# A change to a kernel

A Trainium2 kernel in raw Bass. Each change is traced through the code before it is run; then its result is given, and at the end why.

## The inputs

The reference program's inputs, by name, type and shape:

~~~text
x: float32 [2, 512, 1024]
ctx_4096: float32 [2, 1024, 1024]
L0_attn_attn_qkvw: float32 [1024, 3072]
L0_attn_attn_qkvb: float32 [3072]
L0_attn_attn_ow: float32 [1024, 1024]
L0_attn_attn_ob: float32 [1024]
L0_xattn_x1_scale: float32 [1]
L0_xattn_x1_zp: float32 [1]
L0_xattn_x2_scale: float32 [1]
L0_xattn_x2_zp: float32 [1]
L0_ffn_W_base: float32 [1024, 1024]
L0_ffn_b_base: float32 [1024]
L0_ffn_W_router: float32 [8, 1024]
L0_ffn_A: float32 [8, 16, 1024]
L0_ffn_B: float32 [8, 1024, 16]
~~~

## The kernel

This version passes the check below. Parts that the changes do not touch are left out, as marked.

~~~python
import concourse.bass as bass
from concourse import mybir
from concourse.alu_op_type import AluOpType as ALU
from contextlib import ExitStack
def decoder_layer(nc, xT, x, wqkv, qkvb, ow, ob, ctx_in, scales, wbT, bb, art, bt, out):
    f32, f32r, bf16, u32 = mybir.dt.float32, mybir.dt.float32r, mybir.dt.bfloat16, mybir.dt.uint32
    ACT = mybir.ActivationFunctionType
    AX = mybir.AxisListType.X
    P = 128
    H = x.shape[1]
    TOK = x.shape[0]
    NB = ctx_in.shape[0]
    S = TOK // NB
    KT = H // P
    HD = 32
    HPG = P // HD
    G = H // P
    QT = S // P
    NS = HPG * QT
    UNITS = G * NB
    SM_SCALE = float(HD) ** -0.5
    NE = 8
    ER = art.shape[2] - NE
    R = ER // NE
    SCALING = 32.0 / R
    EPS = 1e-5
    QMAX = 255.0
    MAGIC = 1.5 * 2.0 ** 23
    PACK_HI2, PACK_LO, SHIFT = HD, 2 * HD, 3 * HD
    NT = TOK // P
    PACK_INC = 6 * 16
    es = ExitStack()
    with es:
        KB = 1024
        base = 16512
        def at(name, off, shape, dt):
            return nc.alloc_sbuf_tensor_at(name, shape, dt, offset=base + int(off * KB))
# ... lines 38 to 43 left out
        q_hi = at("q_hi", 100, [P, S], f32r)
        q_lo = at("q_lo", 102, [P, S], f32r)
        k_hi = at("k_hi", 104, [P, S], f32r)
# ... lines 47 to 60 left out
        bias = at("bias", 191.875, [P, G, 3], f32)
# ... lines 62 to 99 left out
        banks = [es.enter_context(nc.psum_tensor(f"bank{i}", [P, 512], f32)) for i in range(8)]
        PROJ0, PROJ1, ST0, CTX = 0, 1, 4, 6
        MAX = (2, 3, 7)
        def rows_bank(s):
            return PROJ1 if isinstance(s, int) and s == UNITS else PROJ0
        def recip_bank(s):
            if isinstance(s, int) and s >= UNITS:
                return PROJ1 if s == UNITS else MAX[2]
            return CTX
        def context_bank(u):
            return PROJ0 if isinstance(u, int) and u == UNITS - 2 else CTX
        ctx_d = nc.dram_tensor("ctx_scratch", [H, TOK], f32).ap()
        c2_d = nc.dram_tensor("c2_scratch", [NB * KT, P, H], bf16).ap()
        x2_d = nc.dram_tensor("x2_scratch", [TOK, H], f32).ap()
        r_d = nc.dram_tensor("r_scratch", [NS, P], f32).ap()
# ... lines 115 to 126 left out
        sem = {n: es.enter_context(nc.semaphore(n)) for n in names}
        big_in = [[es.enter_context(nc.semaphore(f"big_in{b}_{k}")) for k in range(KT)] for b in range(NB)]
        c2_in = [es.enter_context(nc.semaphore(f"c2_in{b}")) for b in range(NB)]
        wq_in = [es.enter_context(nc.semaphore(f"wq_in{half}")) for half in range(2)]
        w_first = [es.enter_context(nc.semaphore(f"w_first{n}")) for n in (1, 2)]
        by_parity = {n: [es.enter_context(nc.semaphore(f"{n}_{q}")) for q in range(2)]
                     for n in ("a_in", "xr_in", "x2_in", "x2_out", "o_out")}
        packed = [es.enter_context(nc.semaphore(f"packed{j}")) for j in range(HPG)]
        block = es.enter_context(nc.Block())
        def steps_of(eng, step):
            step(0, 0, 0)
            step(1, 1, 0)
            step(2, 0, 1)
            step(3, 1, 1)
            with eng.Fori(2, G - 1) as g:
                step(2 * g, 0, g)
                step(2 * g + 1, 1, g)
            for s in range(UNITS - 2, UNITS + 2):
                step(s, s % 2, s // 2)
        def stages(s):
            if not isinstance(s, int):
                return True, True, True
            return s < UNITS, 1 <= s <= UNITS, s >= 2
        def divides(s):
            return not isinstance(s, int) or s >= 3
        def score_slot(n):
            return 2 + (38 * n + 14) // 15
        def wait_alone(eng, semaphore, value):
            eng.wait_ge(semaphore, value)
            eng.sem_inc(sem["passed"], 1)
        def bank(i, lo=0, hi=512):
            return banks[i][:, lo:hi]
        @block.sync
        def _(sp):
            def load_x(b, k):
                sp.dma_start(big_raw[:, k, b * S:(b + 1) * S], xT[k * P:(k + 1) * P, b * S:(b + 1) * S]).then_inc(big_in[b][k], 16)
# ... lines 163 to 168 left out
            for k in range(1, KT):
                load_x(0, k)
            sp.dma_start(bias[:, :, :], qkvb).then_inc(sem["bias_in"], 16)
            for n in (1, 2):
                sp.dma_start(w_raw[:, n], wqkv[0, :, n]).then_inc(w_first[n - 1], 16)
# ... lines 174 to 178 left out
            def pack(s, par, j, which):
                rows = slice(j * HD, (j + 1) * HD)
                if which == "q":
                    parts = ((qp, 0, q_hi), (qp, PACK_HI2, q_lo), (qp, PACK_LO, q_hi))
                else:
                    parts = ((kp, 0, k_hi), (kp, PACK_HI2, k_hi), (kp, PACK_LO, k_lo))
                if not isinstance(s, int) or s >= 2:
                    sp.wait_ge(sem["st_mm"], NS * (s - 2) + QT * (j + 1))
                for dst, row, src in parts:
                    sp.dma_start(dst[row:row + HD, par, j, :].bitcast(f32), src[rows, :].bitcast(f32)).then_inc(packed[j], 16)
            def load_ow(h, projected):
                sp.wait_ge(sem["proj_done"], projected)
                for k in range(KT):
                    sp.dma_start(big_raw[:, k, h * S:(h + 1) * S], ow[k * P:(k + 1) * P, h * S:(h + 1) * S]).then_inc(big_in[h][k], 16)
            def load_c2(b):
                sp.wait_ge(sem["c2_out"], 16 * KT * (b + 1))
                sp.dma_start(c2[:, b], c2_d[b * KT:(b + 1) * KT].rearrange("k p n -> p k n")).then_inc(c2_in[b], 16)
            def store_context(u, q, gu):
                wait_alone(sp, sem["ctx_ok"], u + 1)
                sp.dma_start(ctx_d[bass.ds(gu * P, P), q * S:(q + 1) * S], ctxs[:, :]).then_inc(sem["ctx_out"], 16)
            def store_recip(u):
                wait_alone(sp, sem["r_row_ok"], u + 1)
                if not isinstance(u, int) or u >= 1:
                    wait_alone(sp, sem["r_in"], 16 * HPG * u)
                sp.dma_start(r_d, r_row[:, :]).then_inc(sem["r_out"], 16)
            def spread_recip(u):
                wait_alone(sp, sem["r_out"], 16 * (u + 1))
                if not isinstance(u, int) or u >= 1:
                    wait_alone(sp, sem["ctx_ok"], u)
                for j in range(HPG):
                    sp.dma_start(r_all[j * HD:(j + 1) * HD, :], r_heads[j:j + 1, :].to_broadcast([HD, S])).then_inc(sem["r_in"], 16)
            def step(s, par, g):
                proj, maxima, finish = stages(s)
                if proj:
                    if not isinstance(s, int) or s >= 1:
                        wait_alone(sp, sem["ctxq_ok"], s)
                    sp.dma_start(c_raw[:, :], ctx_tiles[bass.ds(s, 1)].rearrange("a p n -> (a p) n")).then_inc(sem["ctxq_in"], 16)
                if proj and par == 0 and (not isinstance(s, int) or s < UNITS - 2):
                    if isinstance(s, int) and s == 0:
                        sp.wait_ge(sem["wq_lo"], 2)
                    wait_alone(sp, sem["w_split"], 3 * (g + 1) - 1)
                    sp.dma_start(w_raw[:].rearrange("p a k c -> p (a k c)"), wq_v[bass.ds(g + 1, 1)].rearrange("a p n -> (a p) n")).then_inc(sem["w_in"], 16)
                if isinstance(s, int) and s == UNITS - 1:
                    load_ow(0, 3 * s)
# ... lines 223 to 244 left out
                if isinstance(s, int) and s == UNITS - 1:
                    sp.wait_ge(sem["proj_done"], 3 * UNITS)
                    load_c2(0)
                if proj:
# ... lines 249 to 252 left out
                if proj:
                    wait_alone(sp, sem["ctxq_ok"], s + 1)
                    sp.dma_start(c2_d[bass.ds(s, 1)].rearrange("a p n -> (a p) n"), c_q[:, :]).then_inc(sem["c2_out"], 16)
            step(0, 0, 0)
            step(1, 1, 0)
# ... lines 258 to 265 left out
            def load_tile(n, par, i):
                if not isinstance(n, int) or n >= 2:
                    wait_alone(sp, sem["cx_lo_ok"], n - 1)
                sp.dma_start(cx_raw[:, par], ctx_v[:, :, bass.ds(par * S + i * P, P)]).then_inc(by_parity["a_in"][par], 16)
            def load_residual(n, par, i):
                if not isinstance(n, int) or n >= 2:
                    wait_alone(sp, sem["r1_ok"], n - 1)
                sp.dma_start(xres[:, par, :], x[bass.ds(par * S + i * P, P), :]).then_inc(by_parity["xr_in"][par], 16)
            def store_x2(m, par, i):
                wait_alone(sp, sem["x2_ok"], m + 1)
                sp.dma_start(x2_d[bass.ds(par * S + i * P, P), :], qtmp[:, par, :]).then_inc(by_parity["x2_out"][par], 16)
            def load_first_tile(q):
                sp.dma_start(cx_raw[:, q, 0:KT - 1], ctx_v[:, 0:KT - 1, q * S:q * S + P]).then_inc(by_parity["a_in"][q], 16)
            def load_last_group(q):
                sp.wait_ge(sem["ctx_ok"], UNITS - 1 + q)
                sp.dma_start(cx_raw[:, q, KT - 1, :], ctxs[:, 0:P]).then_inc(sem["cx7_in"], 16)
            for j in range(HPG):
                sp.wait_ge(packed[j], PACK_INC * UNITS)
            sp.wait_ge(sem["ctx_out"], 16 * (UNITS - 3))
            load_first_tile(0)
# ... lines 286 to 301 left out
            def load_wb(k):
                sp.dma_start(wb_raw[:, bass.ds(k, 1), :].rearrange("p a n -> p (a n)"), wbT[bass.ds(k * P, P), :]).then_inc(sem["wb_in"], 16)
            load_wb(0)
            load_wb(1)
# ... lines 306 to 319 left out
            def load_x2(n, par, i):
                if not isinstance(n, int) or n >= 2:
                    sp.wait_ge(sem["xb_ok"], n - 1)
                    wait_alone(sp, sem["xt_mm"], n - 1)
                sp.dma_start(x2s[:, par, :], x2_d[bass.ds(par * S + i * P, P), :]).then_inc(by_parity["x2_in"][par], 16)
            for q in range(2):
                sp.wait_ge(by_parity["x2_out"][q], 16)
# ... lines 327 to 336 left out
            def store(n, par, i):
                wait_alone(sp, sem["o_ok"], n + 1)
                sp.dma_start(out[bass.ds(par * S + i * P, P), :], r3[:, par, :]).then_inc(by_parity["o_out"][par], 16)
            sp.wait_ge(by_parity["x2_out"][0], 32)
            load_x2(2, 0, 1)
# ... lines 342 to 361 left out
        def _(pe):
            def split_mm(dst, lhs, rhs, k, last_k, first=None):
                for n, (a, b) in enumerate(((0, 0), (0, 1), (1, 0))):
                    mm = nc.tensor.matmul(dst, lhs[a], rhs[b], start=(k == 0 and n == 0) if first is None else False,
                                          stop=(k == last_k and n == 2))
                return mm
            def step(s, par, g):
# ... lines 369 to 371 left out
                def transpose_v():
                    pe.wait_ge(sem["vT_ok"], s)
                    pe.wait_ge(sem["lo_ok"], 2 * s)
                    if not isinstance(s, int) or s >= 2:
                        pe.wait_ge(sem["m_ok"], s - 1)
                    if isinstance(s, int) and s == 1:
                        pe.wait_ge(sem["const_ok"], 1)
                    for t in range(QT):
                        mm = nc.tensor.transpose(bank(PROJ0, t * P, (t + 1) * P), vT[:, t * P:(t + 1) * P], ident[:, :])
                    mm.then_inc(sem["vt_mm"], 1)
                def project(n):
# ... lines 383 to 386 left out
                    elif k == 0:
                        pe.wait_ge(sem["w_split"], 3 * g + piece)
                        if piece == 0 and not first:
                            pe.wait_ge(sem["vT_ok"], s)
# ... lines 391 to 398 left out
                    if k == KT - 1:
                        mm.then_inc(sem["proj_done"], 1)
                def score(n):
                    j, t = n // QT, n % QT
                    if t == 0:
                        pe.wait_ge(packed[j], PACK_INC * s)
                    if n >= 3:
                        pe.wait_ge(sem["sum_ok"], NS * (s - 1) + n - 2)
                    elif n == 0 and (not isinstance(s, int) or s >= 2):
                        pe.wait_ge(sem["sum_ok"], NS * (s - 1))
                    nc.tensor.matmul(bank(MAX[n % 3]), qp[0:SHIFT, 1 - par, j, t * P:(t + 1) * P],
                                     kp[0:SHIFT, 1 - par, j, :], start=True, stop=True).then_inc(sem["max_mm"], 1)
                def maxima_to_rows():
                    pe.wait_ge(sem["rowmax"], NS * s)
                    if proj:
                        pe.wait_ge(sem["lo_ok"], 2 * s + 2)
                    nc.tensor.transpose(banks[rows_bank(s)][0:NS, 0:P], m_col[:, :], ident[:, :]).then_inc(sem["m_mm"], 1)
                def recip_to_rows():
                    pe.wait_ge(sem["r_ok"], s - 1)
                    if divides(s):
                        pe.wait_ge(sem["ctx_ok"], s - 2)
                    nc.tensor.transpose(banks[recip_bank(s)][0:NS, P:2 * P], r_col[:, :], ident[:, :]).then_inc(sem["r_mm"], 1)
                def score_t(n):
                    j, t = n // QT, n % QT
                    if n == 0:
                        pe.wait_ge(sem["shift_in"], 32 * (s - 1))
                        if isinstance(s, int) and s == 2:
                            pe.wait_ge(sem["plus_ok"], 1)
                    if n >= 2:
                        pe.wait_ge(sem["exp_ok"], NS * (s - 2) + n - 1)
                    nc.tensor.matmul(bank(ST0 + n % 2), kp[0:SHIFT + 2, par, j, t * P:(t + 1) * P],
                                     qp[0:SHIFT + 2, par, j, :], start=True, stop=True).then_inc(sem["st_mm"], 1)
# ... lines 431 to 465 left out
                if maxima:
                    transpose_v()
                if not proj:
                    last_steps()
                    return
                done = 0
                for q in range(3 * NS):
                    if proj and q % 2 == 0:
                        project(q // 2)
                    if maxima and done < NS and q == score_slot(done):
# ... lines 476 to 485 left out
            def column_sums(b, n):
                h, k = n // KT, n % KT
                mm = nc.tensor.matmul(bank(2 - 2 * b + h), onesb[:, :], c2[:, b, k, h * 512:(h + 1) * 512],
                                      start=(k == 0), stop=(k == KT - 1))
                if n == 2 * KT - 1:
                    mm.then_inc(sem["cs_mm"], 1)
            steps_of(pe, step)
            def out_project(n, par, h):
                if h == 0:
                    pe.wait_ge(sem["cx_lo_ok"], n + 1)
                    if not isinstance(n, int) or n >= 1:
                        pe.wait_ge(sem["r1_half"], n)
                    else:
                        pe.wait_ge(sem["corr_ok"], NB)
                elif not isinstance(n, int) or n >= 1:
                    pe.wait_ge(sem["r1_ok"], n)
                for k in range(KT):
# ... lines 503 to 506 left out
                    if h and k == KT // 2 and (not isinstance(n, int) or n >= 1):
                        transpose_c1(n - 1)
                    mm = split_mm(bank(h), (cx_hi[par][:, k, :], cx_lo[par][:, k, :]),
                                  (big_hi[:, k, h * 512:(h + 1) * 512], big_lo[:, k, h * 512:(h + 1) * 512]), k, KT - 1)
                mm.then_inc(sem["a_mm" if h else "a_half"], 1)
            def transpose_c1(m):
                pe.wait_ge(sem["c1_ok"], m + 1)
                if not isinstance(m, int) or m >= 1:
                    pe.wait_ge(sem["c1T_ok"], m)
                c1p = banks[4][:, :].bitcast(bf16)
                for k in range(KT):
                    mm = nc.tensor.transpose(c1p[:, k * P:(k + 1) * P], c1[:, k * P:(k + 1) * P], identb[:, :])
                mm.then_inc(sem["tr_mm"], 1)
            def context_product(m, par):
# ... lines 521 to 527 left out
                for h in range(2):
                    for k in range(KT):
                        mm = nc.tensor.matmul(bank(2 + h), c1T[:, par, k, :], c2[:, par, k, h * 512:(h + 1) * 512],
                                              start=(k == 0), stop=(k == KT - 1))
                mm.then_inc(sem["b_mm"], 1)
            def tail_step(n, par):
                out_project(n, par, 0)
                out_project(n, par, 1)
                if not isinstance(n, int) or n >= 1:
                    context_product(n - 1, 1 - par)
# ... lines 538 to 542 left out
            def transpose_x2(n, par, i):
                pe.wait_ge(by_parity["x2_in"][par], 16 * (i + 1))
                if not isinstance(n, int) or n >= 1:
                    pe.wait_ge(sem["xt_ok"], n)
                for k in range(KT):
                    mm = nc.tensor.transpose(bank(6 + k // 4, (k % 4) * P, (k % 4 + 1) * P), x2s[:, par, k * P:(k + 1) * P], ident[:, :])
                mm.then_inc(sem["xt_mm"], 1)
            def hidden(n):
                pe.wait_ge(sem["xt_ok"], n + 1)
                if isinstance(n, int) and n == 0:
                    pe.wait_ge(sem["art_in"], 16)
                    pe.wait_ge(sem["c1T_ok"], NT - 1)
                else:
                    pe.wait_ge(sem["hw_ok"], n)
                for k in range(KT):
                    mm = nc.tensor.matmul(banks[4][:, 0:ER + NE], x2T[:, k, :], art_sb[:, k, :], start=(k == 0), stop=(k == KT - 1))
                mm.then_inc(sem["h_mm"], 1)
            def base(n, par, h, more=True):
                if h == 0:
# ... lines 562 to 564 left out
                    elif n == 0:
                        pe.wait_ge(sem["r1_ok"], NT)
                    else:
                        pe.wait_ge(sem["t_ok"], NT)
                for k in range(KT):
                    if not more and k == 2:
                        experts(n, par, (0,))
                    if isinstance(n, int) and n == 0:
                        pe.wait_ge(sem["wb_lo_odd" if k % 2 else "wb_lo_even"], h * KT // 2 + k // 2 + 1)
                    split_mm(bank(2 * par + h), (x2T_hi[par][:, k, :], x2T_lo[par][:, k, :]),
                             (big_hi[:, k, h * 512:(h + 1) * 512], big_lo[:, k, h * 512:(h + 1) * 512]), k, -1)
            def transpose_hw(n):
                pe.wait_ge(sem["hw_ok"], n + 1)
                if not isinstance(n, int) or n >= 1:
                    pe.wait_ge(sem["hwtlo_ok"], n)
                    if isinstance(n, int) and n == 1:
                        pe.wait_ge(sem["kc_ok"], NT)
                else:
                    pe.wait_ge(sem["kc_ok"], NT - 1)
                nc.tensor.transpose(banks[5][:, 0:P], hw[:, :], ident[:, :]).then_inc(sem["hwt_mm"], 1)
            def experts(n, par, halves=(0, 1)):
                pe.wait_ge(sem["hwtlo_ok"], n + 1)
                if isinstance(n, int) and n == 0:
                    pe.wait_ge(sem["bt_ok"], 1)
                for h in halves:
                    cols = slice(h * 512, (h + 1) * 512)
                    mm = split_mm(bank(2 * par + h), (hwT_hi[:, :], hwT_lo[:, :]), (bt_hi[:, cols], bt_lo[:, cols]), 0, 0, first=False)
                mm.then_inc(sem["c_mm" if h else "c_half"], 1)
            def last_step(n, par, i, more):
                hidden(n)
                base(n, par, 0)
                if more:
                    transpose_x2(n + 1, 1 - par, i + par)
                transpose_hw(n)
                if isinstance(n, int) and n == 0:
                    transpose_c1(NT - 1)
                base(n, par, 1, more)
                experts(n, par, (0, 1) if more else (1,))
                if isinstance(n, int) and n == 0:
                    context_product(NT - 1, 1)
            transpose_x2(0, 0, 0)
            last_step(0, 0, 0, True)
            last_step(1, 1, 0, True)
            with pe.Fori(1, NT // 2 - 1) as i:
                last_step(2 * i, 0, i, True)
                last_step(2 * i + 1, 1, i, True)
            last_step(NT - 2, 0, NT // 2 - 1, True)
            last_step(NT - 1, 1, NT // 2 - 1, False)
        @block.scalar
        def _(act):
            def split_x(b, ks):
                cols = slice(b * S, (b + 1) * S)
                for k in ks:
                    act.wait_ge(big_in[b][k], 16)
                    nc.scalar.activation(big_hi[:, k, cols], big_raw[:, k, cols], ACT.Identity).then_inc(sem["x_hi_ok"], 1)
            split_x(0, range(KT))
            act.wait_ge(sem["scale_q"], 1)
            def round_ow(h, k):
                cols = slice(h * S, (h + 1) * S)
                act.wait_ge(big_in[h][k], 32)
                nc.scalar.activation(big_hi[:, k, cols], big_raw[:, k, cols], ACT.Identity).then_inc(sem["ow_hi"], 1)
            def step(s, par, g):
                proj, maxima, finish = stages(s)
                prev = not isinstance(s, int) or s >= 1
                def exp_scores(i):
                    j, t = i // QT, i % QT
                    act.wait_ge(sem["st_mm"], NS * (s - 2) + i + 1)
                    if i == 0 and (not isinstance(s, int) or s >= 3):
                        act.wait_ge(sem["pv_mm"], s - 2)
                    nc.scalar.activation(probs[:, j, t, :], bank(ST0 + i % 2), ACT.Exp).then_inc(sem["exp_ok"], 1)
                def exp_sum(n):
                    act.wait_ge(sem["rowmax"], NS * (s - 1) + n + 1)
                    nc.scalar.activation(bank(MAX[n % 3]), bank(MAX[n % 3]), ACT.Exp, bias=m_col[:, n:n + 1],
                                         accum_out=l_col[:, 1 - par, n:n + 1]).then_inc(sem["sum_ok"], 1)
                def round_piece(piece):
                    wait_alone(act, sem["proj_done"], 3 * s + piece + 1)
                    if prev:
                        for h in range(HPG):
                            wait_alone(act, packed[h], PACK_INC * s)
                    nc.scalar.activation((q_hi, k_hi)[piece][:, :], bank(PROJ1 if piece == 0 else PROJ0), ACT.Identity,
                                         bias=bias[:, bass.ds(g, 1), piece:piece + 1].rearrange("p a b -> p (a b)")).then_inc(sem["hi_ok"], 1)
                done = 0
                for q in range(3, 3 * NS + 3):
                    if finish and q % 3 == 0:
                        exp_scores(q // 3 - 1)
                    if maxima and done < NS and q == (score_slot(done) + 3 if proj else 3 * done + 3):
                        exp_sum(done)
                        done += 1
                    if proj and q in (16, 33):
                        round_piece(0 if q == 16 else 1)
                    if isinstance(s, int) and s == 0 and q in (16, 33):
                        split_x(1, range(5) if q == 16 else range(5, KT))
                    if isinstance(s, int) and s == UNITS - 1 and q % 3 == 0 and q // 3 > NS - KT:
                        round_ow(0, q // 3 - 1 - (NS - KT))
                    if isinstance(s, int) and s == UNITS + 1 and q == 21:
                        split_first_tile(0)
                    if isinstance(s, int) and s == UNITS + 1 and q == 39:
                        split_last_group(0)
                if proj:
                    act.wait_ge(sem["proj_done"], 3 * s + 3)
                    if prev:
                        wait_alone(act, sem["vt_mm"], s)
                    nc.scalar.activation(vT[:, :], bank(PROJ1), ACT.Identity,
                                         bias=bias[:, bass.ds(g, 1), 2:3].rearrange("p a b -> p (a b)")).then_inc(sem["vT_ok"], 1)
            step(0, 0, 0)
            step(1, 1, 0)
            step(2, 0, 1)
            step(3, 1, 1)
            with act.Fori(2, G - 1) as g:
                step(2 * g, 0, g)
                step(2 * g + 1, 1, g)
            step(UNITS - 2, 0, G - 1)
            step(UNITS - 1, 1, G - 1)
            step(UNITS, 0, G)
            def split_first_tile(q):
                act.wait_ge(sem["st_mm"], NS * (UNITS - 1 + q))
                act.wait_ge(by_parity["a_in"][q], 16)
                nc.scalar.activation(cx_hi[q][:, 0:KT - 1].rearrange("p k c -> p (k c)"),
                                     cx_raw[:, q, 0:KT - 1].rearrange("p k c -> p (k c)"), ACT.Identity).then_inc(sem["cx_hi_ok"], 1)
            def split_last_group(q):
                act.wait_ge(sem["cx7_in"], 16 * (q + 1))
                nc.scalar.activation(cx_hi[q][:, KT - 1, :], cx_raw[:, q, KT - 1, :], ACT.Identity).then_inc(sem["cx7_hi"], 1)
            step(UNITS + 1, 1, G)
            def split_cx(n, par, i):
                act.wait_ge(by_parity["a_in"][par], 16 * (i + 1))
                if not isinstance(n, int) or n >= 2:
                    act.wait_ge(sem["a_mm"], n - 1)
                nc.scalar.activation(cx_hi[par][:].rearrange("p k c -> p (k c)"), cx_raw[:, par].rearrange("p k c -> p (k c)"), ACT.Identity).then_inc(sem["cx_hi_ok"], 1)
            def copy_c1T(m, q):
                act.wait_ge(sem["tr_mm"], m + 1)
                nc.scalar.activation(c1T[:, q].rearrange("p k c -> p (k c)"), banks[4][:, :].bitcast(bf16), ACT.Copy).then_inc(sem["c1T_ok"], 1)
            def scale_product(m, q):
                act.wait_ge(sem["b_mm"], m + 1)
                act.wait_ge(sem["kc_ok"], m + 1)
                for h in range(2):
                    last = nc.scalar.activation(qtmp[:, q, h * 512:(h + 1) * 512], bank(2 + h), ACT.Identity,
                                                scale=sc[:, 5:6], bias=kcol[:, 1:2])
                last.then_inc(sem["t_ok"], 1)
            def normalise(row, dst, r, wait, done, n):
                act.wait_ge(sem[wait], n + 1)
                nc.scalar.activation(dst, r, ACT.Identity, scale=mv[:, row, 2:3], bias=mv[:, row, 3:4]).then_inc(sem[done], 1)
            def round_wb(h, k):
                cols = slice(h * 512, (h + 1) * 512)
                nc.scalar.activation(big_hi[:, k, cols], wb_raw[:, k, cols], ACT.Identity).then_inc(sem["wb_hi"], 1)
            def copy_x2T(n, par):
                act.wait_ge(sem["xt_mm"], n + 1)
                if not isinstance(n, int) or n >= 1:
                    act.wait_ge(sem["h_mm"], n)
                    act.wait_ge(sem["xtlo_ok"], n)
                for h in range(2):
                    mm = nc.scalar.activation(x2T[:, 4 * h:4 * h + 4, :].rearrange("p k c -> p (k c)"), bank(6 + h), ACT.Copy)
                mm.then_inc(sem["xt_ok"], 1)
            def exp_logits(n):
                act.wait_ge(sem["rv3"], n + 1)
                nc.scalar.activation(rt[:, 8:16], rt[:, 0:8], ACT.Exp, bias=rt[:, 16:17]).then_inc(sem["re_ok"], 1)
            def tail_step(n, par, i):
                prev = not isinstance(n, int) or n >= 1
                last = isinstance(n, int) and n == NT - 1
                if isinstance(n, int) and n == 0:
                    split_last_group(1)
                elif not last:
                    split_cx(n + 1, 1 - par, i + par)
                if prev:
                    copy_c1T(n - 1, 1 - par)
                if last:
# ... lines 730 to 736 left out
                if last:
                    copy_x2T(0, 0)
                if prev:
                    scale_product(n - 1, 1 - par)
                normalise(0, x1s[:, par, :], x1s[:, par, :], "nm1", "x1_ok", n)
                act.wait_ge(sem["x1_ok"], n + 1)
                if not isinstance(n, int) or n >= 2:
                    act.wait_ge(by_parity["x2_out"][par], 16 * i)
                nc.scalar.activation(qtmp[:, par, :], x1s[:, par, :], ACT.Identity, scale=sc[:, 4:5], bias=sc[:, 1:2]).then_inc(sem["qp1"], 1)
                if last:
                    for k in range(2, KT):
                        round_wb(1, k)
                if last:
                    exp_logits(0)
                if prev:
                    normalise(1, qtmp[:, 1 - par, :], x1s[:, 1 - par, :], "nm2", "x2_ok", n - 1)
            for k in range(KT):
# ... lines 754 to 762 left out
            def last_step(n, par, more):
# ... lines 764 to 773 left out
                if not more:
                    nc.scalar.activation(r3[:, par, 0:512], r3[:, par, 0:512], ACT.Identity, scale=mv[:, 0, 2:3], bias=mv[:, 0, 3:4]).then_inc(sem["o_first"], 1)
                    return
                nc.scalar.activation(r3[:, par, :], r3[:, par, :], ACT.Identity, scale=mv[:, 0, 2:3], bias=mv[:, 0, 3:4]).then_inc(sem["o_ok"], 1)
            last_step(0, 0, True)
            last_step(1, 1, True)
# ... lines 780 to 785 left out
        def _(pool):
            def split_w(g_next, piece, done):
                if done is None:
                    pool.wait_ge(w_first[piece - 1], 16)
                else:
                    pool.wait_ge(sem["w_in"], 16 * g_next)
                if done is not None:
                    wait_alone(pool, sem["proj_done"], done)
                if piece == 0:
                    nc.gpsimd.tensor_scalar(w_raw[:, 0], w_raw[:, 0], SM_SCALE, 0.0, ALU.mult, ALU.add).then_inc(sem["w_scaled"], 1)
                    wait_alone(pool, sem["w_scaled"], g_next)
                nc.gpsimd.tensor_scalar(w_hi[:, piece], w_raw[:, piece], 1.0, 0.0, ALU.mult, ALU.add).then_inc(sem["w_hi_ok"], 1)
                pool.wait_ge(sem["w_hi_ok"], 3 * g_next + piece)
                nc.gpsimd.tensor_tensor(w_lo[:, piece], w_raw[:, piece], w_hi[:, piece].bitcast(f32), ALU.subtract).then_inc(sem["w_split"], 1)
            nc.gpsimd.memset(ident[:, :], 0.0).then_inc(sem["idb_ok"], 1)
            nc.gpsimd.memset(onesb[:, :], 1.0).then_inc(sem["idb_ok"], 1)
# ... lines 802 to 807 left out
            nc.gpsimd.tensor_copy(identb[:, :], ident[:, :]).then_inc(sem["const_ok"], 1)
            split_w(0, 1, None)
            split_w(0, 2, None)
            def step(s, par, g):
                proj, maxima, finish = stages(s)
                split = proj and par == 1 and (not isinstance(s, int) or s < UNITS - 1)
                if proj:
                    wait_alone(pool, sem["ctxq_in"], 16 * (s + 1))
                    if isinstance(s, int) and s == 0:
                        pool.wait_ge(sem["sc_ok"], 3)
                    nc.gpsimd.tensor_scalar(c_raw[:, :], c_raw[:, :], sc[:, 6:7], sc[:, 3:4], ALU.mult, ALU.add).then_inc(sem["ctxq_1"], 1)
                if split:
                    split_w(g + 1, 0, 3 * s + 1)
                    split_w(g + 1, 1, 3 * s + 2)
                    split_w(g + 1, 2, 3 * s + 3)
            steps_of(pool, step)
            def residual(par, i):
                pool.wait_ge(by_parity["xr_in"][par], 16 * (i + 1))
                nc.gpsimd.tensor_tensor(xres[:, par, :], xres[:, par, :], ob_sb[:, :], ALU.add).then_inc(sem["xr_ok"], 1)
            def rstd(ve, ok, n, row):
                pool.wait_ge(sem[ve], n)
                nc.gpsimd.tensor_tensor(mv[:, row, 2:3], mv[:, row, 1:2], consts[:, 0:1], ALU.pow).then_inc(sem[ok], 1)
            def split_wb(h, k):
                cols = slice(h * 512, (h + 1) * 512)
                pool.wait_ge(sem["wb_hi"], h * KT + k + 1)
                nc.gpsimd.tensor_tensor(big_lo[:, k, cols], wb_raw[:, k, cols], big_hi[:, k, cols].bitcast(f32), ALU.subtract).then_inc(sem["wb_lo_odd"], 1)
            def tail_step(n, par, i):
                more = not isinstance(n, int) or n < NT
                prev = not isinstance(n, int) or n >= 1
                if more:
                    if isinstance(n, int) and n == 0:
                        pool.wait_ge(sem["const_w"], 16)
                    residual(par, i)
                last = isinstance(n, int) and n == NT - 1
                if prev:
                    q = 1 - par
                    if isinstance(n, int) and n == 1:
                        pool.wait_ge(sem["corr_ok"], NB)
                    pool.wait_ge(sem["qp1"], n)
                    nc.gpsimd.tensor_tensor(x1s[:, q, :], x1s[:, q, :], corr[:, q, :], ALU.add).then_inc(sem["x1c_ok"], 1)
                if last:
                    split_wb(0, 1)
# ... lines 850 to 852 left out
                if last:
                    split_wb(0, 5)
                    split_wb(0, 7)
                    split_wb(1, 1)
                if prev:
                    rstd("ve2", "rstd2", n, 1)
                if last:
                    for k in range(3, KT, 2):
                        split_wb(1, k)
            tail_step(0, 0, 0)
            tail_step(1, 1, 0)
            with pool.Fori(1, NT // 2 - 1) as i:
                tail_step(2 * i, 0, i)
                tail_step(2 * i + 1, 1, i)
            tail_step(NT - 2, 0, NT // 2 - 1)
            tail_step(NT - 1, 1, NT // 2 - 1)
            def last_step(n, par, i):
                pool.wait_ge(by_parity["x2_in"][par], 16 * (i + 1))
                if not isinstance(n, int) or n >= 2:
                    pool.wait_ge(sem["r3_ok"], n - 1)
                nc.gpsimd.tensor_tensor(xb[:, par, :], x2s[:, par, :], bb_sb[:, :], ALU.add).then_inc(sem["xb_ok"], 1)
                if isinstance(n, int) and n == 0:
                    tail_step(NT, 0, NT // 2)
                rstd("ve3", "rstd3", n + 1, 0)
            pool.wait_ge(sem["bt_in"], 32)
            last_step(0, 0, 0)
            last_step(1, 1, 0)
            with pool.Fori(1, NT // 2) as i:
                last_step(2 * i, 0, i)
                last_step(2 * i + 1, 1, i)
        @block.vector
        def _(dve):
            def split_wq(half):
                ks = slice(half * KT // 2, (half + 1) * KT // 2)
                dve.wait_ge(wq_in[half], 16)
                nc.vector.tensor_scalar(w_hi[:, 0, ks], w_raw[:, 0, ks], SM_SCALE, None, ALU.mult).then_inc(sem["wq_hi"], 1)
                dve.wait_ge(sem["wq_hi"], half + 1)
                nc.vector.scalar_tensor_tensor(w_lo[:, 0, ks], w_raw[:, 0, ks], SM_SCALE, w_hi[:, 0, ks].bitcast(f32),
                                               ALU.mult, ALU.subtract).then_inc(sem["wq_lo"], 1)
            def split_x(b, ks):
                cols = slice(b * S, (b + 1) * S)
                for k in ks:
                    if b == 0 and k in (0, 2):
                        split_wq(k // 2)
                    dve.wait_ge(sem["x_hi_ok"], b * KT + k + 1)
                    nc.vector.tensor_tensor(big_lo[:, k, cols], big_raw[:, k, cols], big_hi[:, k, cols].bitcast(f32), ALU.subtract).then_inc(sem["x_lo_ok"], 1)
            split_x(0, range(KT))
            dve.wait_ge(sem["bias_in"], 16)
            nc.vector.tensor_scalar(bias[:, :, 0], bias[:, :, 0], SM_SCALE, None, ALU.mult).then_inc(sem["scale_q"], 1)
            def quant_constants():
                dve.wait_ge(sem["const_in"], 16 * 4)
                nc.vector.reciprocal(sc[:, 4:5], sc[:, 0:1])
                nc.vector.reciprocal(sc[:, 6:7], sc[:, 2:3])
                nc.vector.tensor_scalar(sc[:, 5:6], sc[:, 0:1], sc[:, 2:3], None, ALU.mult)
                nc.vector.tensor_scalar(sc[:, 7:8], sc[:, 1:2], 0.0, QMAX, ALU.max, ALU.min)
                nc.vector.tensor_scalar(sc[:, 8:9], sc[:, 3:4], 0.0, QMAX, ALU.max, ALU.min).then_inc(sem["sc_ok"], 1)
                dve.wait_ge(sem["sc_ok"], 1)
                nc.vector.tensor_scalar(sc[:, 7:9], sc[:, 7:9], MAGIC, -MAGIC, ALU.add, ALU.add).then_inc(sem["sc_ok"], 1)
                dve.wait_ge(sem["sc_ok"], 2)
                nc.vector.tensor_tensor(sc[:, 9:10], sc[:, 7:8], sc[:, 1:2], ALU.subtract)
                nc.vector.tensor_tensor(sc[:, 10:11], sc[:, 8:9], sc[:, 3:4], ALU.subtract).then_inc(sem["sc_ok"], 1)
                dve.wait_ge(sem["sc_ok"], 3)
                for n in range(2):
                    last = nc.vector.tensor_scalar(consts[:, 1 + n:2 + n], sc[:, 7 + n:8 + n], MAGIC, None, ALU.add)
                last.then_inc(sem["sc_ok"], 1)
                dve.wait_ge(sem["sc_ok"], 4)
            def split_ow(h, k):
                cols = slice(h * S, (h + 1) * S)
                dve.wait_ge(sem["ow_hi"], h * KT + k + 1)
                nc.vector.tensor_tensor(big_lo[:, k, cols], big_raw[:, k, cols], big_hi[:, k, cols].bitcast(f32), ALU.subtract).then_inc(sem["ow_lo"], 1)
            def divide(u):
                dve.wait_ge(sem["r_in"], 16 * HPG * (u + 1))
                dve.wait_ge(sem["pv_mm"], u + 1)
                if not isinstance(u, int) or u >= 1:
                    dve.wait_ge(sem["ctx_out"], 16 * u)
                nc.vector.tensor_tensor(ctxs[:, :], bank(context_bank(u)), r_all[:, :], ALU.mult).then_inc(sem["ctx_ok"], 1)
            def invert_sums(u, q):
                dve.wait_ge(sem["sum_ok"], NS * (u + 1))
                if not isinstance(u, int) or u >= 1:
                    dve.wait_ge(sem["r_mm"], u)
                nc.vector.reciprocal(r_col[:, :], l_col[:, q]).then_inc(sem["r_ok"], 1)
            def copy_recip(u):
                dve.wait_ge(sem["r_mm"], u + 1)
                if not isinstance(u, int) or u >= 1:
                    dve.wait_ge(sem["r_out"], 16 * u)
                nc.vector.tensor_copy(r_row[:, :], banks[recip_bank(u + 2)][0:NS, P:2 * P]).then_inc(sem["r_row_ok"], 1)
            def step(s, par, g):
                proj, maxima, finish = stages(s)
                begin = isinstance(s, int) and s == 0
                def low(piece):
                    dve.wait_ge(sem["hi_ok"], 2 * s + piece + 1)
                    hi, lo = ((q_hi, q_lo), (k_hi, k_lo))[piece]
                    nc.vector.scalar_tensor_tensor(lo[:, :], bank(PROJ1 if piece == 0 else PROJ0),
                                                   bias[:, bass.ds(g, 1), piece:piece + 1].rearrange("p a b -> p (a b)"),
                                                   hi[:, :].bitcast(f32), ALU.add, ALU.subtract).then_inc(sem["lo_ok"], 1)
                def clip_context():
                    dve.wait_ge(sem["ctxq_1"], s + 1)
                    if not isinstance(s, int) or s >= 1:
                        dve.wait_ge(sem["c2_out"], 16 * s)
                    nc.vector.tensor_scalar(c_raw[:, :], c_raw[:, :], 0.0, QMAX, ALU.max, ALU.min).then_inc(sem["ctxq_2"], 1)
                def round_context():
                    dve.wait_ge(sem["ctxq_2"], s + 1)
                    nc.vector.tensor_scalar(c_q[:, :], c_raw[:, :], MAGIC, consts[:, 2:3], ALU.add, ALU.subtract).then_inc(sem["ctxq_ok"], 1)
                if maxima:
                    dve.wait_ge(sem["vt_mm"], s)
                    if not isinstance(s, int) or s >= 3:
                        dve.wait_ge(sem["pv_mm"], s - 2)
                    nc.vector.tensor_copy(v_nat[:, 1 - par].rearrange("p t c -> p (t c)"), bank(PROJ0)).then_inc(sem["v_ok"], 1)
                if divides(s):
                    divide(s - 3)
                if finish:
                    invert_sums(s - 2, par)
                for n in range(NS):
                    if maxima:
                        dve.wait_ge(sem["max_mm"], NS * (s - 1) + n + 1)
                        if n == 0 and (not isinstance(s, int) or s >= 2):
                            dve.wait_ge(sem["m_mm"], s - 1)
                        nc.vector.reduce_max(m_col[:, n:n + 1], bank(MAX[n % 3]), AX, negate=True).then_inc(sem["rowmax"], 1)
                    if finish and n == 2:
                        copy_recip(s - 2)
                    if proj and n in (5, 11):
                        low(0 if n == 5 else 1)
                    if proj and n == 8 and not begin:
                        clip_context()
                    if begin and n in (5, 11):
                        split_x(1, range(4) if n == 5 else range(4, KT))
                    if proj and n == 13 and not begin:
                        round_context()
                if begin:
                    quant_constants()
                    clip_context()
                    round_context()
                    nc.vector.memset(kp[SHIFT:SHIFT + 2, :, :, :].bitcast(f32), 1.0).then_inc(sem["plus_ok"], 1)
                if maxima:
                    dve.wait_ge(sem["m_mm"], s)
                    if not isinstance(s, int) or s >= 2:
                        dve.wait_ge(sem["shift_in"], 32 * (s - 1))
                    nc.vector.tensor_copy(m_row[:, 0, :], banks[rows_bank(s)][0:NS, 0:P]).then_inc(sem["m_hi_ok"], 1)
# ... lines 991 to 1002 left out
            def column_correction(b):
                dve.wait_ge(sem["cs_mm"], b + 1)
                for h in range(2):
                    last = nc.vector.tensor_scalar(corr[:, b, h * 512:(h + 1) * 512], bank(2 - 2 * b + h), sc[:, 9:10], sc[:, 5:6], ALU.mult, ALU.mult)
                last.then_inc(sem["corr_ok"], 1)
            def split_first_tile(q):
                dve.wait_ge(sem["cx_hi_ok"], q + 1)
                nc.vector.tensor_tensor(cx_lo[q][:, 0:KT - 1], cx_raw[:, q, 0:KT - 1], cx_hi[q][:, 0:KT - 1].bitcast(f32), ALU.subtract).then_inc(sem["cx_lo_ok"], 1)
            def split_last_group(q):
                dve.wait_ge(sem["cx7_hi"], q + 1)
                nc.vector.tensor_tensor(cx_lo[q][:, KT - 1, :], cx_raw[:, q, KT - 1, :], cx_hi[q][:, KT - 1, :].bitcast(f32), ALU.subtract).then_inc(sem["cx7_lo"], 1)
# ... lines 1014 to 1028 left out
            def split_cx(n, par):
                dve.wait_ge(sem["cx_hi_ok"], n + 1)
                nc.vector.tensor_tensor(cx_lo[par][:, :], cx_raw[:, par], cx_hi[par][:, :].bitcast(f32), ALU.subtract).then_inc(sem["cx_lo_ok"], 1)
            def stats(r, row, n, a, b, c):
                for h in range(2):
                    last = nc.vector.bn_stats(st[:, row, h, :], r[:, h * 512:(h + 1) * 512])
                last.then_inc(sem[a], 1)
                aggregate(row, n, a, b, c)
            def aggregate(row, n, a, b, c):
                wait_alone(dve, sem[a], n)
                nc.vector.bn_aggr(mv[:, row, 0:2], st[:, row].rearrange("p a b -> p (a b)")).then_inc(sem[b], 1)
                dve.wait_ge(sem[b], n)
                nc.vector.tensor_scalar(mv[:, row, 1:2], mv[:, row, 1:2], EPS, None, ALU.add).then_inc(sem[c], 1)
            def minus_mean(row, n, ok, done):
                dve.wait_ge(sem[ok], n)
                nc.vector.tensor_scalar(mv[:, row, 3:4], mv[:, row, 0:1], mv[:, row, 2:3], -1.0, ALU.mult, ALU.mult).then_inc(sem[done], 1)
            def row_correction(m):
                dve.wait_ge(sem["rs_mm"], m + 1)
                nc.vector.tensor_scalar(kcol[:, 0:1], banks[5][:, 0:1], sc[:, 10:11], sc[:, 11:12], ALU.mult, ALU.add).then_inc(sem["k1"], 1)
                dve.wait_ge(sem["k1"], m + 1)
                nc.vector.tensor_scalar(kcol[:, 1:2], kcol[:, 0:1], sc[:, 5:6], None, ALU.mult).then_inc(sem["kc_ok"], 1)
            def add_product(m, q):
                dve.wait_ge(sem["t_ok"], m + 1)
                dve.wait_ge(sem["x1c_ok"], m + 1)
                nc.vector.tensor_tensor(x1s[:, q, :], x1s[:, q, :], qtmp[:, q, :], ALU.add).then_inc(sem["r2_ok"], 1)
            def product_stats(m, q):
                dve.wait_ge(sem["r2_ok"], m + 1)
                stats(x1s[:, q, :], 1, m + 1, "st2", "mv2", "ve2")
            def split_wb(h, k):
                cols = slice(h * 512, (h + 1) * 512)
                dve.wait_ge(sem["wb_hi"], h * KT + k + 1)
                nc.vector.tensor_tensor(big_lo[:, k, cols], wb_raw[:, k, cols], big_hi[:, k, cols].bitcast(f32), ALU.subtract).then_inc(sem["wb_lo_even"], 1)
            def split_x2T(n, par):
                dve.wait_ge(sem["xt_ok"], n + 1)
                if not isinstance(n, int) or n >= 2:
                    dve.wait_ge(sem["c_mm"], n - 1)
                nc.vector.tensor_copy(x2T_hi[par][:].rearrange("p k c -> p (k c)"), x2T[:].rearrange("p k c -> p (k c)")).then_inc(sem["xthi_ok"], 1)
                dve.wait_ge(sem["xthi_ok"], n + 1)
                nc.vector.tensor_tensor(x2T_lo[par][:, :, :], x2T[:, :, :], x2T_hi[par][:, :, :].bitcast(f32), ALU.subtract).then_inc(sem["xtlo_ok"], 1)
            def route(n):
# ... lines 1069 to 1072 left out
                nc.vector.max_index(ridx[:, :], rt[:, 0:8], logits).then_inc(sem["rv2"], 1)
                nc.vector.tensor_scalar(rt[:, 16:17], rt[:, 0:1], -1.0, None, ALU.mult).then_inc(sem["rv3"], 1)
                dve.wait_ge(sem["rv2"], n + 1)
                nc.vector.tensor_copy(rt[:, 21:23], ridx[:, 0:2]).then_inc(sem["rw1"], 1)
                dve.wait_ge(sem["re_ok"], n + 1)
                nc.vector.tensor_tensor(rt[:, 17:18], rt[:, 8:9], rt[:, 9:10], ALU.add).then_inc(sem["weights"], 1)
                dve.wait_ge(sem["weights"], 4 * n + 1)
                nc.vector.reciprocal(rt[:, 18:19], rt[:, 17:18]).then_inc(sem["weights"], 1)
# ... lines 1081 to 1088 left out
                dve.wait_ge(sem["weights"], 4 * n + 4)
                nc.vector.tensor_tensor(rt[:, 24:32], rt[:, 24:32], rt[:, 32:40], ALU.add).then_inc(sem["comb_ok"], 1)
                dve.wait_ge(sem["comb_ok"], n + 1)
                if not isinstance(n, int) or n >= 1:
# ... lines 1093 to 1095 left out
            def split_hw(n):
                dve.wait_ge(sem["hwt_mm"], n + 1)
                if not isinstance(n, int) or n >= 1:
                    dve.wait_ge(sem["c_mm"], n)
                nc.vector.tensor_copy(hwT_hi[:, :], banks[5][:, 0:P]).then_inc(sem["hwthi_ok"], 1)
                dve.wait_ge(sem["hwthi_ok"], n + 1)
                nc.vector.tensor_tensor(hwT_lo[:, :], banks[5][:, 0:P], hwT_hi[:, :].bitcast(f32), ALU.subtract).then_inc(sem["hwtlo_ok"], 1)
            def tail_step(n, par, i):
                prev = not isinstance(n, int) or n >= 1
                last = isinstance(n, int) and n == NT - 1
                q = 1 - par
# ... lines 1107 to 1112 left out
                for h in range(2):
                    cols = slice(h * 512, (h + 1) * 512)
                    nc.vector.tensor_tensor(x1s[:, par, cols], bank(h), xres[:, par, cols], ALU.add).then_inc(sem["r1_ok" if h else "r1_half"], 1)
                if isinstance(n, int) and n == 0:
                    split_last_group(1)
# ... lines 1118 to 1138 left out
                else:
                    dve.wait_ge(sem["ctx_out"], 16 * UNITS)
                nc.vector.tensor_scalar(c1[:, :], qtmp[:, par, :], MAGIC, consts[:, 1:2], ALU.add, ALU.subtract).then_inc(sem["c1_ok"], 1)
                if last:
                    route(0)
# ... lines 1144 to 1156 left out
            def last_step(n, par, i, more):
# ... lines 1158 to 1185 left out
                for h in range(2):
                    cols = slice(h * 512, (h + 1) * 512)
                    dve.wait_ge(sem["c_mm" if h else "c_half"], n + 1 if h else 1)
                    nc.vector.tensor_tensor(r3[:, par, cols], bank(2 * par + h), xb[:, par, cols], ALU.add).then_inc(sem["r3_ok" if h else "r3_half"], 1)
                    dve.wait_ge(sem["r3_ok" if h else "r3_half"], n + 1 if h else 1)
                    last = nc.vector.bn_stats(st[:, 0, h, :], r3[:, par, cols])
                last.then_inc(sem["st3"], 1)
                aggregate(0, n + 1, "st3", "mv3", "ve3")
                minus_mean(0, n + 1, "rstd3", "nm3")
                dve.wait_ge(sem["nm3"], n + 1)
                nc.vector.tensor_scalar(r3[:, par, 512:1024], r3[:, par, 512:1024], mv[:, 0, 2:3], mv[:, 0, 3:4], ALU.mult, ALU.add).then_inc(sem["o_second"], 1)
            dve.wait_ge(sem["bt_in"], 32)
            nc.vector.tensor_copy(bt_hi[:, :], bt_raw[:, :]).then_inc(sem["bt_hi_ok"], 1)
# ... lines 1199 to 1207 left out
def kernel(x, ctx_4096, L0_attn_attn_qkvw, L0_attn_attn_qkvb, L0_attn_attn_ow, L0_attn_attn_ob,
# ... lines 1209 to 1213 left out
    P = 128
    B, S, H = x.shape
    G = H // P
# ... lines 1217 to 1230 left out
    E, R, _ = L0_ffn_A.shape
# ... lines 1232 to 1235 left out
    aps = [nc.dram_tensor(f"in_{n}", a.shape, mybir.dt.from_np(a.dtype), kind="ExternalInput").ap() for n, a in arrays.items()]
    out = nc.dram_tensor("out", (B * S, H), mybir.dt.float32, kind="ExternalOutput").ap()
# ... lines 1238 to 1241 left out
~~~

## The check

Each version is built for the chip and then run in the instruction-level simulator with its race detector on. The run must end, and the outputs must be finite and agree with the reference within bounds. A version can fail by a data race, a semaphore race, a deadlock, NaN or inf, wrong values, a read of memory that it has not written, or a refusal by the build. The simulator fills memory that was never written with NaN and refuses most reads of bytes that still belong to an earlier tile.

## Change 1, to the kernel above

~~~diff
--- before.py
+++ after.py
@@ -636,13 +636,6 @@
                     act.wait_ge(sem["rowmax"], NS * (s - 1) + n + 1)
                     nc.scalar.activation(bank(MAX[n % 3]), bank(MAX[n % 3]), ACT.Exp, bias=m_col[:, n:n + 1],
                                          accum_out=l_col[:, 1 - par, n:n + 1]).then_inc(sem["sum_ok"], 1)
-                def round_piece(piece):
-                    wait_alone(act, sem["proj_done"], 3 * s + piece + 1)
-                    if prev:
-                        for h in range(HPG):
-                            wait_alone(act, packed[h], PACK_INC * s)
-                    nc.scalar.activation((q_hi, k_hi)[piece][:, :], bank(PROJ1 if piece == 0 else PROJ0), ACT.Identity,
-                                         bias=bias[:, bass.ds(g, 1), piece:piece + 1].rearrange("p a b -> p (a b)")).then_inc(sem["hi_ok"], 1)
                 done = 0
                 for q in range(3, 3 * NS + 3):
                     if finish and q % 3 == 0:
@@ -650,8 +643,6 @@
                     if maxima and done < NS and q == (score_slot(done) + 3 if proj else 3 * done + 3):
                         exp_sum(done)
                         done += 1
-                    if proj and q in (16, 33):
-                        round_piece(0 if q == 16 else 1)
                     if isinstance(s, int) and s == 0 and q in (16, 33):
                         split_x(1, range(5) if q == 16 else range(5, KT))
                     if isinstance(s, int) and s == UNITS - 1 and q % 3 == 0 and q // 3 > NS - KT:
@@ -940,8 +931,14 @@
                 proj, maxima, finish = stages(s)
                 begin = isinstance(s, int) and s == 0
                 def low(piece):
-                    dve.wait_ge(sem["hi_ok"], 2 * s + piece + 1)
                     hi, lo = ((q_hi, q_lo), (k_hi, k_lo))[piece]
+                    wait_alone(dve, sem["proj_done"], 3 * s + piece + 1)
+                    if not isinstance(s, int) or s >= 1:
+                        for h in range(HPG):
+                            wait_alone(dve, packed[h], PACK_INC * s)
+                    nc.vector.tensor_scalar(hi[:, :], bank(PROJ1 if piece == 0 else PROJ0),
+                                            bias[:, bass.ds(g, 1), piece:piece + 1].rearrange("p a b -> p (a b)"), None, ALU.add).then_inc(sem["hi_ok"], 1)
+                    wait_alone(dve, sem["hi_ok"], 2 * s + piece + 1)
                     nc.vector.scalar_tensor_tensor(lo[:, :], bank(PROJ1 if piece == 0 else PROJ0),
                                                    bias[:, bass.ds(g, 1), piece:piece + 1].rearrange("p a b -> p (a b)"),
                                                    hi[:, :].bitcast(f32), ALU.add, ALU.subtract).then_inc(sem["lo_ok"], 1)
~~~

### Trace

1. The diff, in order.
   - Scalar queue: `round_piece` is deleted. It waited on `proj_done` and on all four `packed[h]`, read bank PROJ1 or PROJ0 and `bias`, wrote `q_hi` or `k_hi`, and incremented `hi_ok`.
   - Scalar queue: its calls at q = 16 and q = 33 are deleted.
   - Vector queue, `low(piece)`: the wait on `hi_ok` at the top goes. New there are the waits on `proj_done` and `packed[h]`, a `tensor_scalar` that writes `q_hi`/`k_hi` and increments `hi_ok`, and a wait on `hi_ok` before the old subtraction.

2. Values of `hi_ok`. In step 0, piece 0 raises it to 1 and waits for 2*0+0+1 = 1; piece 1 raises it to 2 and waits for 2. At s = 5 the targets are 11 and 12. At the last projecting step, s = UNITS-1, they are 2*UNITS-1 and 2*UNITS. One increment goes with each target and all come from one queue, so the count holds. The new read of `hi` by the subtraction is closed by `wait_alone(dve, sem["hi_ok"], 2 * s + piece + 1)`.

3. Operand legality. The new `tensor_scalar` has one PSUM tensor input, one SBUF [P,1] pointer scalar and an SBUF f32r output. The subtraction beside it already uses the same bank and the same `bass.ds(g, 1)` pointer form. `w_hi` already receives f32r output from a Vector `tensor_scalar` with a single operation. One PSUM tensor input is within the limit the Trainium skill's PSUM page gives for VectorE. The addition computes the same fp32 sum as Identity with a bias. Nothing here suggests a refusal or a wrong value.

4. Can the previous unit's pack DMAs still be reading `q_hi` when it is overwritten? `pack` issues six DMAs per head and unit (three each for q and k), 96 counts per head. At s = 1 the vector queue waits for 96 on each of the four semaphores, at s = 5 for 480. Counts for unit s need `hi`/`lo` of unit s, which are produced after the piece 0 wait. The full count is therefore the older DMAs' own completion, and the overwrites of `hi` and `lo` are both covered. At piece 1 the q packs of the same unit may already add counts, but this queue has already passed 96*s.

5. Can the moved waits form a cycle? With S = 512 as the bank width implies, QT = 4 and NS = 16. The vector queue calls `low(0)` after the maximum n = 5. `score_slot(5)` is 2 + 204//15 = 15, and the last K tile of piece 0 is issued at q = 14, before it. `low(1)` follows n = 11: `score_slot(11)` = 2 + 432//15 = 30, and the last tile of piece 1 is also issued at q = 30, projection first. The tensor queue therefore reaches `proj_done` without needing a later maximum. For `packed`, head 3 of unit s-1 waits for `st_mm` = NS*(s-3)+16, whose matmuls belong to tensor step s-1. The printed lines show no cycle; some SP lines and the body of `project` are left out.

6. Banks. Piece 0 is read from PROJ1 and piece 1 from PROJ0, now by one engine instead of two. The scalar queue still reads PROJ1 for piece 2 after `proj_done` = 3*s+3. The guard between piece 0's readers and the piece 2 matmuls is in left-out lines. `lo_ok` still comes after both reads, so a guard on it still covers them. Removing the scalar read adds no second engine to a bank.

7. Who writes `bias`, and who orders that write before each reader? The DMA fills it with 16 counts on `bias_in`. Then the vector queue runs:
   `dve.wait_ge(sem["bias_in"], 16)`
   `nc.vector.tensor_scalar(bias[:, :, 0], bias[:, :, 0], SM_SCALE, None, ALU.mult).then_inc(sem["scale_q"], 1)`
   The only printed wait on `scale_q` is `act.wait_ge(sem["scale_q"], 1)` on the scalar queue. Before the change, `low(0)` waited for `hi_ok`, raised by a scalar instruction issued after that wait. So scale write, `scale_q`, scalar activation, `hi_ok`, vector read was a closed chain.

8. Does the new first read have such a chain? At s = 0, `proj` is true, `maxima` and `finish` are false, and `divides(0)` is false. Loop trips n = 0 to 4 issue nothing. At n = 5, `low(0)` is called before `split_x(1, range(4))`. It waits only for `proj_done` ≥ 1, because `packed` is skipped at s = 0. It then issues the `tensor_scalar` with pointer scalar `bias[:, 0, 0:1]`. Those bytes belong to the `bias[:, :, 0]` write, and no other Vector engine instruction lies between the two.

9. Could `proj_done` = 1 imply the scale write? It follows the piece 0, k = 7 matmul of unit 0. Its inputs are `big_hi`/`big_lo` columns of batch 0 and `w_hi`/`w_lo` piece 0. Their producers raise `x_hi_ok`, `x_lo_ok` up to 8, `wq_hi` and `wq_lo` up to 2. All the vector ones come from `split_x(0, range(KT))` and the `split_wq` calls inside it, before the scale instruction in program order. The scalar ones precede `act.wait_ge(sem["scale_q"], 1)`. Completion of earlier vector instructions says nothing of a later one. Part of `project`'s waits is left out, but no printed producer of its operands lies after the scale write.

10. Does queue order on the vector engine close it? The Trainium skill's VectorE page says the DRAIN does not make a same-engine read-after-write safe, and names a [P,1] value used as the next operation's per-partition scalar as the stale case; a semaphore is the first remedy it lists. The long wait for the projection makes a stale value improbable in time, but it is not an ordering edge with the scale write. The same queue waits on its own semaphores elsewhere for this purpose, such as `sc_ok` 1 to 4 and `wq_hi`. Question 7 thus ends in an open pair.

11. Extent. The subtraction of piece 0 waits for `hi_ok` = 1, raised by an instruction behind the scale write, so in-order completion covers it and all later reads. Piece 1 reads column 1, which the scale instruction does not write. On the scalar queue, the `vT` activation reads column 2 and still lies behind `scale_q`. The single exposed access is the first `tensor_scalar` of `low(0)` in step 0.

12. Weighing. Semaphore counts, packs, banks, legality and progress close on the printed lines. The fault met first is the unordered vector write of `bias[:, :, 0]` against the vector read of `bias[:, 0, 0:1]` in step 0. It exists in the ordering on every schedule, early in the run. The forecast is a data race on `bias`; the remaining doubt is a left-out wait in `project` that might reach `scale_q`.

Verdict before the run: it fails with a data race (chance of passing: 12 in 100).

### Result

The version failed with a data race.

~~~text
RaceCondition: Single-core race (core 0)
READ(bias_72) without proper synchronization with prior op WRITE(bias_72) which is DVE instruction #13, but this READ is only synchronized with DVE instructions through #12.
Prior Instruction I-4754 : DVE TensorScalarPtr wait:S[bias_in]>=16 out=[dt.float32@bias_72_set:[[24, 128], [3, 8]]] in=[dt.float32@bias_72_set:[[24, 128], [3, 8]], 0.1767766952966369] op0=AluOpType.mult reverse0=False op1=AluOpType.bypass reverse1=False apply_transpose=False is_tensor_scalar_addr=False is_scalar_tensor_tensor=False is_tensor_tensor_scan=False negate_second_output=False  update:S[scale_q]++1
Current Instruction I-4757 : DVE TensorScalarPtr out=[dt.float32r@q_hi_55_set:[[512, 128], [1, 512]]] in=[dt.float32@bank1_set:[[512, 128], [1, 512]], dt.float32@bias_72_set:[[24, 128], [1, 1]]] op0=AluOpType.add reverse0=False op1=AluOpType.bypass reverse1=False apply_transpose=False is_tensor_scalar_addr=False is_scalar_tensor_tensor=False is_tensor_tensor_scan=False negate_second_output=False  update:S[hi_ok]++1
~~~

## Trying a fix

Step 10 found this pair. WRITE(bias_72) is I-4754, DVE instruction #13, raising scale_q; READ(bias_72) is I-4757, the new tensor_scalar into q_hi, covered only through #12. The repair must make the vector queue wait for scale_q = 1 before step 0.

~~~diff
--- before.py
+++ after.py
@@ -891,4 +891,5 @@
             dve.wait_ge(sem["bias_in"], 16)
             nc.vector.tensor_scalar(bias[:, :, 0], bias[:, :, 0], SM_SCALE, None, ALU.mult).then_inc(sem["scale_q"], 1)
+            dve.wait_ge(sem["scale_q"], 1)
             def quant_constants():
                 dve.wait_ge(sem["const_in"], 16 * 4)
~~~

The wait follows the scale write in the same queue, so every later vector read of bias is ordered behind its completion. The printed code raises scale_q once, and the scalar queue's wait for 1 is unchanged, so neither a deadlock nor a count error should follow. The remaining risk is a second fault from the moved packed or proj_done waits, or in left-out guards on the banks and packs; the printed orderings for these close. Chance of passing: 84 in 100.

The patched version passed the check.

The run confirms that the missing edge was the fault and that no second one lay behind it in the simulator; the patched version was not run on a chip. The patch cures the fault with one real wait and keeps the whole move. The wait need not come before step 0, as the try says: it could also stand in `low`, before the new `tensor_scalar`, for piece 0 at s = 0.

## Why change 1 failed

The rule comes from the message, and the VectorE skill page agrees that queue order alone is not enough: a Vector read of bytes that an earlier Vector instruction wrote needs a wait that covers the write, or an explicit drain between the two.

In the passing kernel the rounding ran on the scalar queue behind its one wait on `scale_q`, and the Vector subtraction inherited that order through `hi_ok`.

On a chip, not run: the page measures a stale [P,1] scalar between consecutive Vector operations without a semaphore. If `bias` arrives late, `proj_done` may already be met. A stale value would enter `q_hi` only. `q_lo` is taken against that same `q_hi` after the `hi_ok` wait, so much of the error would be made up there. The size of the harm is therefore unclear.

The trace in hindsight. The forecast was right. Step 8 decided it, with steps 7 and 9 tracing the lost `scale_q` chain and showing that `proj_done` does not replace it; these three hold. Recounted: `packed` 4 heads with 96 each, 480 at s = 5; `score_slot(5)` = 15 and `score_slot(11)` = 30; last tiles at q = 14 and 30. Steps 5, 6 and 9 rested partly on left-out lines. The message settles the doubt in step 12 about a hidden wait in `project`. The pass of the patched version settles, for the simulator, the doubts about banks, packs and progress. Step 10's claim that the projection wait makes a stale value improbable is a guess, since `proj_done` may be met before a late `bias` load ends.

To carry over. When an operation moves to another engine's queue, list every one-time wait its old queue had passed earlier, and check for each operand that those waits ordered that the new queue is still ordered after its write, by a wait of its own or through a chain of waits, even when the new queue itself wrote that operand, where an explicit drain between the two serves too.
